# A change to a kernel

A Trainium2 kernel in raw Bass. Each change is traced through the code before it is run; then its result is given, and at the end why.

## The inputs

From the reference program:

~~~python
kernel_name = 'mk_xattn_seq_d1_seqx_r2_4d67ff'
_drawn_inputs = setup_inputs
def setup_inputs(seed: int=0):
    np.random.seed(seed)
    _w = jnp.asarray
    def _rec_inputs():
        import jax
        import jax.numpy as jnp
        _rk = jax.random.key(seed)
        x = -0.0002928 + 1 * jax.random.normal(jax.random.fold_in(_rk, 1), (8, 224, 512), jnp.float32)
        _lenS = 224 - jax.random.randint(jax.random.fold_in(_rk, 7), (8,), 0, max(1, 224 // 4) + 1, jnp.int32)
        _lenS2 = 750 - jax.random.randint(jax.random.fold_in(_rk, 8), (8,), 0, max(1, 750 // 4) + 1, jnp.int32)
        _ctx_1024P = jax.random.normal(jax.random.fold_in(_rk, 11), (8, 16, 512), jnp.float32)
        _ctx_1024c = jax.random.dirichlet(jax.random.fold_in(_rk, 511), 0.3 * jnp.ones((16,), jnp.float32), (8, 750))
        _ctx_1024t = jnp.einsum('bsk,bkd->bsd', _ctx_1024c, _ctx_1024P)
        _ctx_1024t = _ctx_1024t * jax.lax.rsqrt(jnp.mean(jnp.square(_ctx_1024t)) + 1e-12) * 0.953939
        ctx_1024 = -1.39393e-06 + 0.999914 * (_ctx_1024t + 0.3 * jax.random.normal(jax.random.fold_in(_rk, 611), (8, 750, 512), jnp.float32))
        return (x, ctx_1024)
    x, ctx_1024 = _rec_inputs()
    def _L0_xattn_setup():
        import jax, jax.numpy as jnp
        import numpy as np
        D_MODEL = 512
        HEADS = 16
        D_K = D_MODEL // HEADS
        key = jax.random.key(seed)
        ks = jax.random.split(key, 12)
        B, S = (2, 1024)
        s = 1.0 / np.sqrt(D_MODEL)
        return {'queries': jax.random.normal(ks[0], (B, S, D_MODEL), jnp.float32), 'keys': jax.random.normal(ks[1], (B, S, D_MODEL), jnp.float32), 'values': jax.random.normal(ks[2], (B, S, D_MODEL), jnp.float32), 'Wq': jax.random.normal(ks[3], (D_MODEL, D_MODEL), jnp.float32) * s, 'bq': jnp.zeros((D_MODEL,), jnp.float32), 'Wk': jax.random.normal(ks[4], (D_MODEL, D_MODEL), jnp.float32) * s, 'bk': jnp.zeros((D_MODEL,), jnp.float32), 'Wv': jax.random.normal(ks[5], (D_MODEL, D_MODEL), jnp.float32) * s, 'bv': jnp.zeros((D_MODEL,), jnp.float32), 'Wo': jax.random.normal(ks[6], (D_MODEL, D_MODEL), jnp.float32) * s, 'bo': jnp.zeros((D_MODEL,), jnp.float32), 'gamma': jnp.ones((D_MODEL,), jnp.float32), 'beta': jnp.zeros((D_MODEL,), jnp.float32)}
    _L0_xattn_all = _L0_xattn_setup()
    _L0_xattn_in = {k: v for k, v in _L0_xattn_all.items() if k in ('Wq', 'bq', 'Wk', 'bk', 'Wv', 'bv', 'Wo', 'bo', 'gamma', 'beta')}
    del _L0_xattn_all
    return {'x': x, 'ctx_1024': ctx_1024, 'L0_xattn_Wq': _L0_xattn_in['Wq'], 'L0_xattn_bq': _L0_xattn_in['bq'], 'L0_xattn_Wk': _L0_xattn_in['Wk'], 'L0_xattn_bk': _L0_xattn_in['bk'], 'L0_xattn_Wv': _L0_xattn_in['Wv'], 'L0_xattn_bv': _L0_xattn_in['bv'], 'L0_xattn_Wo': _L0_xattn_in['Wo'], 'L0_xattn_bo': _L0_xattn_in['bo'], 'L0_xattn_gamma': _L0_xattn_in['gamma'], 'L0_xattn_beta': _L0_xattn_in['beta']}
def setup_inputs(seed=0):
    import zlib
    import numpy as np
    out = dict(_drawn_inputs(seed))
    spreads = {'L0_xattn_bq': (0.0, 0.422),
     'L0_xattn_bk': (0.0, 0.8),
     'L0_xattn_bv': (0.0, 0.1),
     'L0_xattn_bo': (0.0, 0.1),
     'L0_xattn_gamma': (1.0, 0.2),
     'L0_xattn_beta': (0.0, 0.1)}
    factors = {}
    for name, (base, spread) in spreads.items():
        noise = np.random.default_rng([zlib.crc32(name.encode()), seed]).standard_normal(out[name].shape)
        drawn = base * np.exp(spread * noise) if base else spread * noise
        out[name] = jnp.asarray(drawn.astype(out[name].dtype))
    for name, factor in factors.items():
        out[name] = (out[name] * factor).astype(out[name].dtype)
    return out
~~~

## The kernel

This version passes the check below. Parts that the changes do not touch are left out, as marked.

~~~python
from contextlib import ExitStack
import concourse.bass as bass
from concourse import mybir
F32 = mybir.dt.float32
F16 = mybir.dt.float16
ALU = mybir.AluOpType
ACT = mybir.ActivationFunctionType
AX = mybir.AxisListType
WSCALE = 16.0
DMA = 16
def build(nc, x, ctx_tokens, Wq, bq, Wk, bk, Wv, bv, Wo, bo, gamma, beta, out):
    B, NQ, D = x.shape
    NK = ctx_tokens.shape[1]
    HEADS = 16
    DK = D // HEADS
    P = 128
    DT = D // P
    QP = NQ // 2
    KT = 6
    KP = NK // KT
    KH = NK // 2
    HG = P // DK
    UNITS = HEADS // HG
    UNIT = 2 * HG
    STEPS = UNIT * UNITS
    LAST = B - 1
    SCORE_SCALE = 1.0 / (WSCALE * WSCALE * float(DK) ** 0.5)
    SPLIT_ROWS = ((0, 0), (1, 0), (0, 1))
    STACK_ROWS = DK * len(SPLIT_ROWS)
    STACK_DMAS = 4
    CT = -(-NK // P)
    CTX_TILES = [slice(P * i, min(P * i + P, NK)) for i in range(CT)]
    X_TILES = [slice(P * i, min(P * i + P, NQ)) for i in range(2)]
    ROW_BLOCK = 16
    NK_PAD = -(-NK // ROW_BLOCK) * ROW_BLOCK
    HALF_TILES = CT // 2
    BANK_COLS = 512
    RING = 2
    PIECES = 3 * HG
    EVEN = (((0, 0, 0),) * 2 + ((2, 0, 0),) * 6) * UNITS
    PIECES_IN = ((0, 0, 0), (0, 0, 0), (1, 1, 1), (1, 0, 0), (1, 1, 0), (1, 1, 1), (1, 0, 0), (1, 1, 0)) * UNITS
    AHEAD, INSIDE, BEHIND = range(3)
    WO_HALF = DT // 2
    WARM_UP = 8
    KEEP_UP = 4
    MAX_SCALE = 1024.0
    NU = B * UNITS
    VECTOR_HEADS = (HG * (NU - 1) - 2, HG * (NU - 1) - 1)
    assert QP * 2 == NQ and KP * KT == NK and UNITS % 2 == 0 and STACK_ROWS + HG <= P and KT == 6
    assert all(sum(sum(n) for n in PIECES_IN[i:i + UNIT]) == PIECES for i in range(0, STEPS, UNIT))
    VISIT = 1
    OWN = {0: ("K", 2, 1), 2: ("Q", 2), 4: ("K", 3, 1), 5: ("V", 3), 7: ("V", 4), 8: ("Q", 3), 10: ("V", 5)}
    NEXT = {12: ("K", 0, 0), 13: ("K", 1, 0), 15: ("V", 0), 16: ("V", 1), 21: ("K", 0, 1), 23: ("K", 1, 1), 24: ("Q", 0),
            26: ("Q", 1), 28: ("V", 2), 29: ("K", 2, 0), 31: ("K", 3, 0)}
    SPLIT = {1: (("ctxT", 0), ("ctxT", 1)), 2: (("ctxT", 2),), 9: (("ctxT", 3), ("ctxT", 4)), 10: (("ctxT", 5),),
             17: (("xT", 0), ("xT", 1))}
    SPLIT_ORDER = [t for s in sorted(SPLIT) for t in SPLIT[s]]
    SPLIT_SLOTS = 4
    FIRST_READERS = (("K", 0, 0), ("K", 0, 1), ("Q", 0))
    LAST_READERS = {("ctxT", 2): ("V", 3), ("ctxT", 3): ("V", 4), ("ctxT", 4): ("V", 5), ("ctxT", 5): ("V", 5),
                    ("xT", 0): ("Q", 3), ("xT", 1): ("Q", 3)}
    OUTPUT = {18: ("O", 0), 20: ("O", 1)}
    FIRST = {1: ("V", 2), 9: ("W", "o", 1), 18: ("W", "o", 2), 20: ("W", "o", 3)}
    LATE = {12: ("V", 0), 13: ("V", 1), 15: ("V", 2)}
    TASK_BANKS = 2
    IN_BANKS = (0, 1, 2, 4, 5, 7)
    VISIT_BANK = IN_BANKS.index(VISIT) % TASK_BANKS
    EARLY = {s: t for s, t in NEXT.items() if t not in LATE.values()}
    EARLY_V = [t[1] for t in NEXT.values() if t[0] == "V"]
    assert all(s % UNIT in IN_BANKS and s % UNIT != VISIT for t in (OWN, NEXT, OUTPUT) for s in t) and len(IN_BANKS) % TASK_BANKS == 0
    assert not OWN.keys() & NEXT.keys() and not (OWN.keys() | NEXT.keys()) & OUTPUT.keys()
    O_STEPS = sorted(OUTPUT)
    SUMS_BEHIND = 2
    STAGES = {**{("attend", k): (2, VISIT) for k in range(KT)}, "sum_keys": (2, SUMS_BEHIND), "copy": (2, 3), ("invert", 0): (2, 4),
              ("invert", 1): (2, 4), "scale": (2, 5), "high": (2, 6), "low": (2, 7)}
    SPREAD = {**{("attend", k): (2, 2 + k) for k in range(KT)}, "sum_keys": (2, 7), "copy": (3, 0), ("invert", 0): (3, 1),
              ("invert", 1): (3, 2), "scale": (3, 3), "high": (3, 4), "low": (3, 5)}
    SPREAD_FROM = NU - UNITS
    TAIL = {NU - 3: {"copy": 0, ("invert", 0): 1, ("invert", 1): 2, "scale": 3, "high": 4, "low": 5},
            NU - 2: {**{("attend", k): max(k, 1) for k in range(KT)}, "sum_keys": 5, "copy": 6, ("invert", 0): 7, ("invert", 1): 8,
                     "scale": 9, "high": 10, "low": 10},
            NU - 1: {"copy": 11, ("invert", 0): 12, ("invert", 1): 13, "scale": 14, "high": 15, "low": 16}}
    HIGH_STEP, LOW_STEP = STAGES["high"][1], STAGES["low"][1]
    GAMMA_STEPS = (3 * UNIT + 2, 3 * UNIT + 5)
    SUM_STEPS = ((1, 4, 0), (1, 5, 1), (1, 7, 2), (2, 0, 3))
    assert UNIT + LOW_STEP < O_STEPS[0] and O_STEPS[1] < 2 * UNIT + HIGH_STEP
    STEP_OF = {t: s for s, t in {**OWN, **NEXT, **OUTPUT}.items()}
    SPLIT_KINDS = ("ctxT", "xT", "K", "Q", "W")
    prologue = [("W", "k", 0), ("ctxT", 0), ("ctxT", 1), ("ctxT", 2), ("xT", 0), ("xT", 1), ("W", "k", 1), ("W", "k", 2),
                ("K", 0, 0), ("K", 1, 0), ("W", "k", 3), ("ctxT", 3), ("ctxT", 4), ("ctxT", 5), ("K", 2, 0), ("W", "q", 0),
                ("W", "q", 1), ("K", 0, 1), ("Q", 0), ("W", "q", 2), ("W", "q", 3), ("K", 1, 1), ("W", "v", 0),
                ("W", "v", 1), ("Q", 1), ("W", "v", 2), ("W", "v", 3), ("K", 3, 0), ("W", "o", 0), ("V", 0), ("V", 1)]
    PRO = len(prologue)
    PRO_BIASES = prologue.index(("K", 0, 0))
    def prologue_inputs(t):
        if t[0] not in "KQV":
            return []
        found = [("W", "v", f) for f in range(DT)] if t[0] == "V" else [("W", t[0].lower(), t[1])]
        return found + inputs_of(t)
    def tasks_of(b):
        known = isinstance(b, int)
        found = dict(OWN) if not known or b < B else {}
        found.update(NEXT if not known or b < LAST - 1 else EARLY if b == LAST - 1 else LATE if b == LAST else {})
        found.update(OUTPUT if not known or b > 0 else FIRST)
        return found
    def is_last(u):
        return isinstance(u, int) and u == NU - 1
    def vector_sums(n):
        return isinstance(n, int) and n in VECTOR_HEADS
    def sums_on_gpsimd(n):
        return n - sum(i < n for i in VECTOR_HEADS) if isinstance(n, int) else n
    def has_next(b):
        return not isinstance(b, int) or b < LAST
    def for_next(b, s):
        return s in NEXT and has_next(b)
    def has_output(b):
        return OUTPUT.items() <= tasks_of(b).items()
    def iteration_tasks(b):
        found, splits = {}, 0
        for place, (s, t) in enumerate(sorted(tasks_of(b).items())):
            found[s] = (t, place, splits)
            splits += t[0] in SPLIT_KINDS
        return found
    def tasks_before(b):
        if isinstance(b, int):
            return PRO + sum(len(tasks_of(i)) for i in range(b))
        return PRO + len(FIRST) - len(OUTPUT) + (len(OWN) + len(NEXT) + len(OUTPUT)) * b
    def splits_before(b):
        found = prologue + ([] if isinstance(b, int) and b == 0 else list(FIRST.values()))
        return len([t for t in found if t[0] in SPLIT_KINDS]) + len([t for t in {**OWN, **NEXT}.values() if t[0] in SPLIT_KINDS]) * b
    def inputs_of(t):
        if t[0] == "Q":
            return [("xT", 0), ("xT", 1)]
        first, n = (KP * t[1], KP) if t[0] == "V" else (KH * t[2], KH)
        return [("ctxT", i) for i in range(first // P, (first + n - 1) // P + 1)]
    def split_place(t):
        return SPLIT_ORDER.index(t), SPLIT_ORDER.index(t) % SPLIT_SLOTS
    def slot_before(t):
        n, slot = split_place(t)
        same = [i for i in range(len(SPLIT_ORDER)) if i % SPLIT_SLOTS == slot]
        at = same.index(n)
        return (SPLIT_ORDER[same[at - 1]], 0) if at else (SPLIT_ORDER[same[-1]], 1)
    def rows_of(t):
        tokens = (CTX_TILES if t[0] == "ctxT" else X_TILES)[t[1]]
        return tokens.stop - tokens.start
    def batch_of(t, s, b):
        return b - 1 if s in OUTPUT else b + 1 if for_next(b, s) else b
    def saved_by(b, step):
        found = sorted(tasks_of(b))
        if step < 0:
            return -1 if step < -1 and not (isinstance(b, int) and b == 0) else 0
        return sum(s <= step for s in found)
    def user_before(s):
        i = IN_BANKS.index(s % UNIT) - TASK_BANKS
        return s - s % UNIT + IN_BANKS[i] - (UNIT if i < 0 else 0)
    with ExitStack() as stack:
        def sb(name, shape, dt=F32):
            return stack.enter_context(nc.sbuf_tensor(name, shape, dt))
        def psum(name, shape):
            return stack.enter_context(nc.psum_tensor(name, shape, F32))
        def sem(name):
            return stack.enter_context(nc.semaphore(name))
        ps_scores = psum("ps_scores", [P, RING, 2 * BANK_COLS])
        ps_scoresT = psum("ps_scoresT", [P, 2, 512])
        ps_task = psum("ps_task", [P, TASK_BANKS, BANK_COLS])
# ... lines 166 to 168 left out
        PRO_BANKS = len(pro_banks)
        SUMS = 256
# ... lines 171 to 174 left out
        ctxT = sb("ctxT", [P, 2, DT, NK_PAD], F16)
        xT = sb("xT", [P, 2, DT, NQ], F16)
        KQ = NK + NQ
# ... lines 178 to 212 left out
        stacked = [[sem(f"stacked{g}_{h}") for h in range(HG)] for g in range(UNITS)]
        stacked_by_pool = [sem(f"stacked_by_pool{h}") for h in range(HG)]
        stored = sem("stored")
        scores_ready, maxima_turned, scoresT_ready = sem("scores_ready"), sem("maxima_turned"), sem("scoresT_ready")
        task_ready, attn_ready, sums_ready = sem("task_ready"), sem("attn_ready"), sem("sums_ready")
        maxima_saved, probs_ready, attn_copied = sem("maxima_saved"), sem("probs_ready"), sem("attn_copied")
        high_saved, attn_high_saved = sem("high_saved"), sem("attn_high_saved")
        top_ready, task_saved = sem("top_ready"), sem("task_saved")
        top_zero = sem("top_zero")
        recip_ready, attn_scaled, attn_low_saved = sem("recip_ready"), sem("attn_scaled"), sem("attn_low_saved")
        last_sums_ready, last_ready = sem("last_sums_ready"), sem("last_ready")
        stats_ready, mean_ready, centered, bias_ready = sem("stats_ready"), sem("mean_ready"), sem("centered"), sem("bias_ready")
        ones_ready, ident_zero, ident_ready = sem("ones_ready"), sem("ident_zero"), sem("ident_ready")
# ... lines 226 to 230 left out
        def need(eng, s, value):
            if not isinstance(value, int) or value > 0:
                eng.wait_ge(s, value)
        def dram(t, b):
            return t[b] if isinstance(b, int) else t[bass.ds(b, 1)].rearrange("a t d -> (a t) d")
        def batches(iteration):
            for b in range(B + 1):
                iteration(b, b % 2)
        def unit_before(b, g, back):
            u = UNITS * b + g - back
            return u if not isinstance(u, int) or 0 <= u < NU else None
        def due(stage, b, s):
            if isinstance(b, int) and b == B:
                return [(u, u % UNITS) for u in TAIL if TAIL[u].get(stage) == s]
            found = []
            for stages in (STAGES, SPREAD):
                back, at = stages[stage]
                u = unit_before(b, s // UNIT, back)
                spread = isinstance(u, int) and u >= SPREAD_FROM
                if s % UNIT == at and u is not None and spread == (stages is SPREAD):
                    found.append((u, (s // UNIT - back) % UNITS))
            return found
        def head_and_tiles(u, piece):
            if is_last(u):
                return piece % HG, piece // HG
            return piece // 3, piece % 3
        def has_step(b, s):
            return not isinstance(b, int) or 0 <= STEPS * b + s < STEPS * B
        def task_bank(b, s):
            if isinstance(b, int) and b == B:
                return ps_task[:, O_STEPS.index(s)]
            if isinstance(b, int) and b == LAST and s >= 2 * UNIT:
                return ps_task[:, 1 - VISIT_BANK]
            return ps_task[:, IN_BANKS.index(s % UNIT) % TASK_BANKS]
        def to_save(b, s):
            at, of = (s - 1, b) if s else (STEPS - 1, b - 1)
            if isinstance(of, int) and of < 0 or at not in tasks_of(of):
                return None
            t, place, splits = iteration_tasks(of)[at]
            return t, tasks_before(of) + place, splits_before(of) + splits, task_bank(of, at), batch_of(t, at, of), for_next(of, at)
# ... lines 271 to 275 left out
            at = user_before(s)
            tasks = tasks_of(b)
            while at >= 0 and at not in tasks and at % UNIT != VISIT:
                at = user_before(at)
            return unit_before(b, at // UNIT, 2) if at >= 0 and at % UNIT == VISIT else None
        def pieces_of(b, s, *places):
            table = EVEN if isinstance(b, int) and (b == B or b == LAST and s >= UNIT) else PIECES_IN
            first = sum(sum(n) for n in table[s - s % UNIT:s])
            return [first + i for place in places for i in range(sum(table[s][:place]), sum(table[s][:place + 1]))]
        def split_views(t, bank, part):
            kind = t[0]
            if kind in ("ctxT", "xT"):
                tokens, of = (CTX_TILES, ctxT) if kind == "ctxT" else (X_TILES, xT)
                n = rows_of(t)
                return of[:, part, :, tokens[t[1]]], bank[:, 0:DT * n].rearrange("p (k t) -> p k t", k=DT), None
            if kind == "W":
                return wT[t[1]][:, part, :, P * t[2]:P * t[2] + P], bank[:, :].rearrange("p (k f) -> p k f", k=DT), None
            g = t[1]
            if kind == "K":
                return parts[:, g, part, KH * t[2]:KH * t[2] + KH], bank[:, 0:KH], bias16["k"][:, g:g + 1]
            return parts[:, g, 1 - part, Qc], bank[:, 0:NQ], bias16["q"][:, g:g + 1]
        def ctx_home(b, half):
            return ctx_in_first if isinstance(b, int) and b == 0 and half == 1 else ctx_in
        def tokens_in(t, batch):
            return ctx_home(batch, t[1] // HALF_TILES)[:, t[1] % HALF_TILES] if t[0] == "ctxT" else x_in[:, t[1]]
        def padded_rows(t):
            return -(-rows_of(t) // ROW_BLOCK) * ROW_BLOCK
        def tokens_turned(t):
            of = ctxT if t[0] == "ctxT" else xT
            start = P * t[1]
            return of[:, :, :, start:start + padded_rows(t)]
# ... lines 307 to 318 left out
        def _(sp):
# ... lines 320 to 327 left out
            def load_x(b):
                for i, rows_of_x in enumerate(X_TILES):
                    sp.dma_start(x_in[0:rows_of(("xT", i)), i], dram(x, b)[rows_of_x]).then_inc(x_loaded, DMA)
            def turn(t):
                sp.dma_start_transpose(tokens_turned(t),
                                       token_parts[0:padded_rows(t), split_place(t)[1]].rearrange("p a d -> p (a d)")).then_inc(turned[t], DMA)
            def load_resid(b):
                sp.dma_start(resid[0:QP], dram(x, b).rearrange("(q p) d -> p q d", p=QP)).then_inc(resid_loaded, DMA)
            def store(b, q):
                sp.dma_start(dram(out, b).rearrange("(q p) d -> p q d", p=QP)[:, q], y[0:QP, q]).then_inc(stored, DMA)
            def load_w(w, W):
                sp.dma_start(w_in[:, "qkv".index(w)], W.rearrange("(t p) d -> p t d", p=P)).then_inc(w_loaded[w][0], DMA)
            def load_wo_half(half):
                rows_in = Wo[P * WO_HALF * half:P * WO_HALF * (half + 1)].rearrange("(t p) d -> p t d", p=P)
                sp.dma_start(wo_in[half], rows_in).then_inc(wo_loaded[half], DMA)
            def load_wk_rows(f):
                sp.dma_start(w_in[:, "qkv".index("k"), f], Wk[P * f:P * f + P]).then_inc(w_loaded["k"][f], DMA)
# ... lines 345 to 364 left out
            def iteration(b, parity):
                tasks = iteration_tasks(b)
                before = tasks_before(b)
                def after(*kinds):
                    return before + max(tasks[STEP_OF[t]][1] for t in kinds) + 1
                moved_readers = max((place + 1 for s, (t, place, _) in tasks.items() if isinstance(b, int) and b == 0 and s in FIRST and t[0] == "V"), default=0)
                def wait_split(t):
                    sp.wait_ge(token_low_saved, len(SPLIT_ORDER) * b + split_place(t)[0] + 1)
                def turn_when_free(t):
                    sp.wait_ge(task_ready, after(LAST_READERS[t]) if t in LAST_READERS else before + moved_readers)
                    sp.sem_inc(split_seen, 1)
                    wait_split(t)
                    sp.sem_inc(split_seen, 1)
                    turn(t)
                def store_half(q):
                    if isinstance(b, int) and b == B:
                        sp.wait_ge(last_ready, q + 1)
                    else:
                        sp.wait_ge(y_ready, 2 * (b - 1) + q + 1)
                    store(b - 1, q)
                more_loads = has_next(b) and not (isinstance(b, int) and b == LAST - 1)
                def fill(g, *kinds):
                    sp.wait_ge(task_saved, after(*kinds))
                    fill_stack(sp, g, stacked[g])
                if has_next(b):
                    for i in range(2):
                        turn_when_free(("ctxT", i))
                    wait_split(("ctxT", 2))
                    load_ctx(b + 1, 1)
                    turn_when_free(("ctxT", 2))
                if 0 in tasks:
                    fill(2, ("K", 2, 1), ("Q", 2))
                if has_next(b):
                    for i in range(3, CT):
                        turn_when_free(("ctxT", i))
                    if more_loads:
                        load_ctx(b + 2, 0)
                if 0 in tasks:
                    fill(3, ("K", 3, 1), ("Q", 3))
                if has_next(b):
                    for i in range(2):
                        turn_when_free(("xT", i))
                    if more_loads:
                        load_x(b + 2)
                    fill(0, ("K", 0, 0), ("K", 0, 1), ("Q", 0))
                if has_output(b):
                    for q in range(2):
                        store_half(q)
                if has_next(b):
                    fill(1, ("K", 1, 0), ("K", 1, 1), ("Q", 1))
                if has_output(b) and has_step(b, 0):
                    sp.wait_ge(stored, 2 * DMA * b)
                    load_resid(b)
# ... lines 418 to 420 left out
        def _(pe):
# ... lines 422 to 498 left out
            def scores_keymajor(u, g, piece):
                h, j = head_and_tiles(u, piece)
                if piece == 0:
                    pe.wait_ge(maxima_saved, u + 1)
                elif piece == 1:
                    need(pe, probs_ready, PIECES * u)
                else:
                    pe.wait_ge(probs_ready, PIECES * u + piece - 1)
                for i in range(2):
                    k = 2 * j + i
                    last = nc.tensor.matmul(ps_scoresT[0:KP, piece % 2, NQ * i:NQ * i + NQ],
                                            stacks[:, g, h, KP * k:KP * k + KP], stacks[:, g, h, Qc],
                                            start=True, stop=True)
                last.then_inc(scoresT_ready, 1)
            def attend(u, g, k, batch, of_batch):
                if k == 0:
                    pe.wait_ge(probs_ready, PIECES * (u + 1))
                    if isinstance(u, int) and u >= SPREAD_FROM:
                        pe.wait_ge(attn_copied, u)
                if g == 0 and k not in EARLY_V:
                    place = next(place for t, place, _ in iteration_tasks(batch).values() if t == ("V", k))
                    pe.wait_ge(task_saved, tasks_before(batch) + place + 1)
                for h in range(HG):
                    c = DK * h
                    last = nc.tensor.matmul(ps_attn[c:c + DK, 0:NQ], v[of_batch][0:KP, k, P * g + c:P * g + c + DK],
                                            probsT[0:KP, g % 2, h, k, :], start=(k == 0), stop=(k == KT - 1),
                                            tile_position=(0, c))
                last.then_inc(attn_ready, 1)
            def attend_last(k):
                u, g = NU - 1, UNITS - 1
                pe.wait_ge(probs_ready, PIECES * u + HG * (k // 2 + 1))
                for bank, signal in ((0, attn_ready), (1, sums_ready)):
# ... lines 531 to 536 left out
                    if bank == 0 or k == KT - 1:
                        last.then_inc(signal, 1)
            def sum_keys(u, g):
                pe.wait_ge(head_sums_ready, sums_on_gpsimd(HG * (u + 1)))
                if isinstance(u, int):
                    need(pe, last_sums_ready, sum(n < HG * (u + 1) for n in VECTOR_HEADS))
                for h in range(HG):
                    c = DK * h
                    last = nc.tensor.matmul(ps_attn[c:c + DK, SUMS:SUMS + NQ], ones[0:KP, :], head_sums[0:KP, g % 2, h, :],
                                            start=True, stop=True, tile_position=(0, c))
                last.then_inc(sums_ready, 1)
# ... lines 548 to 550 left out
            for n, t in enumerate(prologue):
                if n >= PRO_BANKS:
                    pe.wait_ge(task_saved, n - PRO_BANKS + 1)
                if n == PRO_BIASES:
                    pe.wait_ge(bias_loaded, 3 * DMA)
                    nc.tensor.transpose(ps_scoresT[:, 0, 0:3 * DT], bias_rows[:], ident[0:3 * DT, 0:3 * DT]).then_inc(bias_turned, 1)
                if t[0] in "KQV":
                    pe.wait_ge(task_saved, max(prologue.index(i) for i in prologue_inputs(t)) + 1)
                task(t, n, pro_banks[n % PRO_BANKS], 0)
                if n == 0:
                    for _ in range(KEEP_UP):
                        nc.tensor.matmul(ps_scoresT[:, 0, 0:P], ident[:], ident[:], start=True, stop=True)
            pe.wait_ge(task_saved, max(n for n in range(PRO) if n % PRO_BANKS < len(score_banks)) + 1)
            pe.wait_ge(pick_ready, 1)
            pe.wait_ge(ones_ready, 1)
            scores(0, 0)
            def iteration(b, parity):
                tasks = iteration_tasks(b)
                before = tasks_before(b)
                for s in range(STEPS):
                    g = s // UNIT
                    if has_step(b, s + 1):
                        scores((s + 1) % STEPS, b if s < STEPS - 1 else b + 1)
                    u = unit_before(b, g, 1)
                    if u is not None:
                        if s % UNIT == 0:
                            turn_maxima(u, (g - 1) % UNITS)
                        for piece in pieces_of(b, s, AHEAD):
                            scores_keymajor(u, (g - 1) % UNITS, piece)
                    if due(("attend", 0), b, s) and not (isinstance(b, int) and b == B):
                        pe.wait_ge(task_saved, before + saved_by(b, s - TASK_BANKS))
                    for k in range(KT):
                        for u, g_u in due(("attend", k), b, s):
                            attend(u, g_u, k, b if g >= 2 else b - 1, parity if g >= 2 else 1 - parity)
                    if s % UNIT != SUMS_BEHIND:
                        for u, g_u in due("sum_keys", b, s):
                            sum_keys(u, g_u)
                    if isinstance(b, int) and b == B:
                        for k in range(KT):
                            if s == 4 + k:
                                attend_last(k)
                    if s in tasks:
                        t, place, _ = tasks[s]
                        alone = isinstance(b, int) and b == LAST and s >= 2 * UNIT
                        pe.wait_ge(task_saved, before + (saved_by(b, s - 1 if alone else user_before(s)) if not (isinstance(b, int) and b == B) else 0))
                        if t in FIRST_READERS:
                            for i in inputs_of(t):
                                pe.wait_ge(turned[i], DMA * batch_of(t, s, b))
                        visited = visit_before(b, s)
                        if visited is not None:
                            pe.wait_ge(attn_copied, visited + 1)
                        if isinstance(b, int) and b == B:
                            project_output(t[1], task_bank(b, s), [UNITS - 1], b - 1).then_inc(task_ready, 1)
                        else:
                            u = unit_before(b, g, 1)
                            inside = [(u, (g - 1) % UNITS, piece) for piece in pieces_of(b, s, INSIDE)] if u is not None else []
                            task(t, before + place, task_bank(b, s), batch_of(t, s, b), inside)
                    u = unit_before(b, g, 1)
                    if u is not None:
                        for piece in pieces_of(b, s, *((BEHIND,) if s in tasks else (INSIDE, BEHIND))):
                            scores_keymajor(u, (g - 1) % UNITS, piece)
                    if s % UNIT == SUMS_BEHIND:
                        for u, g_u in due("sum_keys", b, s):
                            sum_keys(u, g_u)
                    if isinstance(b, int) and b == B and s == 2 * UNIT - 1:
                        pe.wait_ge(task_saved, before)
                        pe.wait_ge(attn_copied, NU - 1)
                        for at, (t, _, _) in tasks.items():
                            project_output(t[1], task_bank(b, at), range(UNITS - 1), b - 1)
            batches(iteration)
        @block.scalar
        def _(act):
            def high_part(t, n, bank):
                if t[0] not in SPLIT_KINDS:
                    return
                act.wait_ge(task_ready, n + 1)
                dst, src, b16 = split_views(t, bank, 0)
                if b16 is not None:
                    nc.scalar.activation(dst, src, ACT.Identity, bias=b16).then_inc(high_saved, 1)
                else:
                    nc.scalar.activation(dst, src, ACT.Copy, scale=WSCALE if t[0] == "W" else 1.0).then_inc(high_saved, 1)
            def token_high(t, batch):
                if t[0] == "ctxT":
# ... lines 634 to 638 left out
                rows_in = slice(0, padded_rows(t))
                nc.scalar.copy(token_parts[rows_in, split_place(t)[1], 0], tokens_in(t, batch)[rows_in]).then_inc(token_high_saved, 1)
            def save_maxima(u, g):
                act.wait_ge(maxima_turned, u + 1)
                nc.scalar.activation(stacks[STACK_ROWS:STACK_ROWS + HG, g, :, Qc],
                                     ps_scoresT[0:HG, 0:1, 0:NQ].broadcast_to([HG, HG, NQ]),
                                     ACT.Copy, scale=1.0 / MAX_SCALE).then_inc(maxima_saved, 1)
            def exp(u, g, piece):
# ... lines 647 to 651 left out
                nc.scalar.activation(probsT[0:KP, g % 2, h, 2 * j:2 * j + 2, :].rearrange("p k q -> p (k q)"),
                                     ps_scoresT[0:KP, piece % 2, 0:2 * NQ], ACT.Exp, scale=SCORE_SCALE).then_inc(probs_ready, 1)
            def copy_attn(u):
                act.wait_ge(sums_ready, u + 1)
                need(act, attn_low_saved, u)
                source = (ps_attn if not is_last(u) else ps_scores[:, 0]).rearrange("p (a q) -> p a q", a=2)
                nc.scalar.copy(attn_sums[:], source[:, :, 0:NQ]).then_inc(attn_copied, 1)
            def center(q, batch):
                act.wait_ge(mean_ready, 2 * batch + q + 1)
                nc.scalar.activation(y[0:QP, q], y[0:QP, q], ACT.Identity, bias=mean_var[0:QP, q, 0:1],
                                     scale=-1.0).then_inc(centered, 1)
            def attn_high(u, g, task_n):
                act.wait_ge(attn_scaled, u + 1)
                if task_n is not None:
                    act.wait_ge(task_ready, task_n)
                nc.scalar.activation(attn_parts[:, 0, g, :], attn, ACT.Identity,
                                     bias=bias16["v"][:, g:g + 1]).then_inc(attn_high_saved, 1)
            for n, t in enumerate(prologue):
                if n == PRO_BIASES:
                    act.wait_ge(bias_ready, 3)
                high_part(t, n, pro_banks[n % PRO_BANKS])
            def iteration(b, parity):
                tasks = iteration_tasks(b)
                before = tasks_before(b)
                for s in range(STEPS):
                    g = s // UNIT
                    saved = to_save(b, s)
                    if saved is not None:
                        t, n, _, bank, _, _ = saved
                        high_part(t, n, bank)
                    for u, _ in due("copy", b, s):
                        copy_attn(u)
                    u = unit_before(b, g, 1)
                    if u is not None:
                        if s % UNIT == 0:
                            save_maxima(u, (g - 1) % UNITS)
                        for piece in pieces_of(b, s, AHEAD, INSIDE):
                            exp(u, (g - 1) % UNITS, piece)
                    if has_next(b):
                        for t in SPLIT.get(s, ()):
                            token_high(t, b + 1)
                    for u, g_u in due("high", b, s):
                        after_o = before + tasks[O_STEPS[1]][1] + 1 if g_u == 0 and has_output(b) else None
                        attn_high(u, g_u, after_o)
                    if has_output(b) and s - 3 in O_STEPS:
                        center(O_STEPS.index(s - 3), b - 1)
                    u = unit_before(b, g, 1)
                    if u is not None:
                        for piece in pieces_of(b, s, BEHIND):
                            exp(u, (g - 1) % UNITS, piece)
            batches(iteration)
        @block.vector
        def _(dve):
            def save_task(t, n, splits, bank, batch, parity):
                kind = t[0]
                if kind in SPLIT_KINDS:
                    dst, src, b16 = split_views(t, bank, 1)
                    high = split_views(t, bank, 0)[0]
                    dve.wait_ge(high_saved, splits + 1)
                    if kind == "W":
                        nc.vector.scalar_tensor_tensor(dst, src, WSCALE, high, ALU.mult, ALU.subtract).then_inc(task_saved, 1)
                    elif b16 is not None:
                        nc.vector.scalar_tensor_tensor(dst, src, b16, high, ALU.add, ALU.subtract).then_inc(task_saved, 1)
                    else:
                        nc.vector.tensor_tensor(dst, src, high, ALU.subtract).then_inc(task_saved, 1)
                elif kind == "V":
                    dve.wait_ge(task_ready, n + 1)
                    nc.vector.tensor_copy(v[parity][0:KP, t[1]], bank[0:KP, :]).then_inc(task_saved, 1)
                else:
                    q = t[1]
                    dve.wait_ge(task_ready, n + 1)
                    if q == 0:
                        dve.wait_ge(resid_ready, 2 * (batch + 1))
                    nc.vector.scalar_tensor_tensor(y[0:QP, q], bank[0:QP, :], 1.0 / (WSCALE * WSCALE), resid[0:QP, q],
                                                   ALU.mult, ALU.add).then_inc(task_saved, 1)
                    dve.wait_ge(task_saved, n + 1)
                    nc.vector.bn_stats(stats[0:QP, q], y[0:QP, q]).then_inc(stats_ready, 1)
            def token_low(t, batch):
                dve.wait_ge(token_high_saved, len(SPLIT_ORDER) * (batch - 1) + split_place(t)[0] + 1)
                rows_in, slot = slice(0, padded_rows(t)), split_place(t)[1]
                nc.vector.tensor_tensor(token_parts[rows_in, slot, 1], tokens_in(t, batch)[rows_in], token_parts[rows_in, slot, 0],
                                        ALU.subtract).then_inc(token_low_saved, 1)
            def mean_of(q):
                nc.vector.bn_aggr(mean_var[0:QP, q], stats[0:QP, q]).then_inc(mean_ready, 1)
            def times_gamma(q, batch):
                dve.wait_ge(centered, 2 * batch + q + 1)
                dve.wait_ge(rstd_ready, 2 * batch + q + 1)
                nc.vector.scalar_tensor_tensor(y[0:QP, q], y[0:QP, q], rstd[0:QP, q:q + 1], rows["gamma"][0:QP],
                                               ALU.mult, ALU.mult).then_inc(y_scaled, 1)
            def last_beta(q, batch):
                dve.wait_ge(y_scaled, 2 * batch + q + 1)
                nc.vector.tensor_tensor(y[0:QP, q], y[0:QP, q], rows["beta"][0:QP], ALU.add).then_inc(last_ready, 1)
            def row_max(s, T, unit):
                g, h, q = s // UNIT, s % UNIT // 2, s % 2
                if s % UNIT == 0:
                    need(dve, maxima_turned, unit - 1)
                dve.wait_ge(scores_ready, T + 1)
                nc.vector.tensor_reduce(top[0:QP, g % 2, HG * q + h:HG * q + h + 1], ps_scores[0:QP, s % RING, 0:NK],
                                        AX.X, ALU.max).then_inc(top_ready, 1)
            def invert_sums(u, half):
                cols = slice(QP * half, QP * half + QP)
                dve.wait_ge(attn_copied, u + 1)
                nc.vector.reciprocal(recip[:, cols], recip[:, cols]).then_inc(recip_ready, 1)
            def scale_attn(u):
                dve.wait_ge(recip_ready, 2 * (u + 1))
                nc.vector.tensor_tensor(attn, attn, recip, ALU.mult).then_inc(attn_scaled, 1)
            def sum_head(u, g, h):
                dve.wait_ge(probs_ready, PIECES * u + 3 * h + 3)
                nc.vector.tensor_reduce(head_sums[0:KP, g % 2, h, :], probsT[0:KP, g % 2, h].rearrange("p k q -> p q k"),
                                        AX.X, ALU.add).then_inc(last_sums_ready, 1)
            def attn_low(u, g):
                dve.wait_ge(attn_high_saved, u + 1)
                nc.vector.scalar_tensor_tensor(attn_parts[:, 1, g, :], attn, bias16["v"][:, g:g + 1],
                                               attn_parts[:, 0, g, :], ALU.add, ALU.subtract).then_inc(attn_low_saved, 1)
            nc.vector.memset(top[:], 0.0).then_inc(top_zero, 1)
            splits = 0
            for n, t in enumerate(prologue):
                if n == PRO_BIASES:
                    dve.wait_ge(bias_turned, 1)
                    for i, w in enumerate("kqv"):
                        nc.vector.tensor_scalar(bias16[w][:], ps_scoresT[:, 0, DT * i:DT * i + DT], WSCALE, None,
                                                ALU.mult).then_inc(bias_ready, 1)
                    dve.wait_ge(bias_ready, 3)
                save_task(t, n, splits, pro_banks[n % PRO_BANKS], 0, 0)
                splits += t[0] in SPLIT_KINDS
            dve.wait_ge(top_zero, 1)
            row_max(0, 0, 0)
            def iteration(b, parity):
                tasks = iteration_tasks(b)
                before = tasks_before(b)
                for s in range(STEPS):
                    T = STEPS * b + s
                    g = s // UNIT
                    if has_output(b) and s - 2 in O_STEPS:
                        dve.wait_ge(stats_ready, 2 * (b - 1) + O_STEPS.index(s - 2) + 1)
                    saved = to_save(b, s)
                    if saved is not None and saved[0][0] == "V":
                        t, n, splits, bank, batch, of_next = saved
                        save_task(t, n, splits, bank, batch, 1 - parity if of_next and s else parity)
                    if has_step(b, s + 1):
                        row_max((s + 1) % STEPS, T + 1, UNITS * b + (s + 1) // UNIT)
                    if has_output(b) and s - 2 in O_STEPS:
                        mean_of(O_STEPS.index(s - 2))
                    if saved is not None and saved[0][0] != "V":
                        t, n, splits, bank, batch, of_next = saved
                        save_task(t, n, splits, bank, batch, parity)
                    for back, i, h in SUM_STEPS:
                        u = unit_before(b, g, back)
                        if u is not None and s % UNIT == i and vector_sums(HG * u + h):
                            sum_head(u, (g - back) % UNITS, h)
                    for half in range(2):
                        for u, _ in due(("invert", half), b, s):
                            invert_sums(u, half)
                    for u, _ in due("scale", b, s):
                        scale_attn(u)
                    for u, g_u in due("low", b, s):
                        attn_low(u, g_u)
                    if has_next(b):
                        for t in SPLIT.get(s, ()):
                            token_low(t, b + 1)
                    if has_output(b) and s in GAMMA_STEPS:
                        dve.wait_ge(gamma_turned, 1)
                        times_gamma(GAMMA_STEPS.index(s), b - 1)
                        if isinstance(b, int) and b == B:
                            last_beta(GAMMA_STEPS.index(s), b - 1)
            batches(iteration)
        @block.gpsimd
        def _(pool):
# ... lines 820 to 849 left out
            def add_bo(q, batch):
                if q == 0:
                    pool.wait_ge(resid_loaded, DMA * (batch + 1))
                nc.gpsimd.tensor_tensor(resid[0:QP, q], resid[0:QP, q], rows["bo"][0:QP], ALU.add).then_inc(resid_ready, 1)
            def rstd_of(q, batch):
                pool.wait_ge(mean_ready, 2 * batch + q + 1)
                nc.gpsimd.tensor_tensor(var_eps[0:QP, q:q + 1], mean_var[0:QP, q, 1:2], eps[0:QP], ALU.add).then_inc(var_eps_ready, 1)
                pool.wait_ge(var_eps_ready, 2 * batch + q + 1)
                nc.gpsimd.tensor_tensor(rstd[0:QP, q:q + 1], var_eps[0:QP, q:q + 1], minus_half[0:QP], ALU.pow).then_inc(rstd_ready, 1)
            def plus_beta(q, batch):
                pool.wait_ge(y_scaled, 2 * batch + q + 1)
                nc.gpsimd.tensor_tensor(y[0:QP, q], y[0:QP, q], rows["beta"][0:QP], ALU.add).then_inc(y_ready, 1)
            pool.wait_ge(task_saved, prologue.index(("Q", 1)) + 1)
            fill_stack(pool, 1, stacked_by_pool)
            pool.wait_ge(rows_loaded, 3 * DMA)
            nc.gpsimd.tensor_scalar(rows["gamma"][0:QP], rows["gamma"][0:QP], -1.0, None, ALU.mult).then_inc(gamma_turned, 1)
            def iteration(b, parity):
                for s in range(STEPS):
                    g = s // UNIT
                    for back, i, h in SUM_STEPS:
                        u = unit_before(b, g, back)
                        if u is not None and s % UNIT == i and not vector_sums(HG * u + h) and not is_last(u):
                            sum_head(u, (g - back) % UNITS, h)
                    if has_output(b):
                        for q in range(2):
                            if s == 9 + q:
                                add_bo(q, b - 1)
                            if s == O_STEPS[q] + 2:
                                rstd_of(q, b - 1)
                        for q in range(2):
                            if s == GAMMA_STEPS[q] + 1 and not (isinstance(b, int) and b == B):
                                plus_beta(q, b - 1)
            batches(iteration)
_INS = ["x", "ctx_1024", "L0_xattn_Wq", "L0_xattn_bq", "L0_xattn_Wk", "L0_xattn_bk", "L0_xattn_Wv", "L0_xattn_bv",
        "L0_xattn_Wo", "L0_xattn_bo", "L0_xattn_gamma", "L0_xattn_beta"]
def kernel(**inputs):
# ... lines 886 to 890 left out
    for name in _INS:
        a = np.ascontiguousarray(inputs[name])
        arrays[f"in_{name}"] = a
        args.append(nc.dram_tensor(f"in_{name}", a.shape, mybir.dt.from_np(a.dtype), kind="ExternalInput").ap())
    result = nc.dram_tensor("out_y", inputs["x"].shape, F32, kind="ExternalOutput").ap()
# ... lines 896 to 899 left out
~~~

## The check

Each version is built for the chip and then run in the instruction-level simulator with its race detector on. The run must end, and the outputs must be finite and agree with the reference within bounds. A version can fail by a data race, a semaphore race, a deadlock, NaN or inf, wrong values, a read of memory that it has not written, or a refusal by the build. The simulator fills memory that was never written with NaN and refuses most reads of bytes that still belong to an earlier tile.

## Change 1, to the kernel above

~~~diff
--- before.py
+++ after.py
@@ -38,7 +38,7 @@
     RING = 2
     PIECES = 3 * HG
     EVEN = (((0, 0, 0),) * 2 + ((2, 0, 0),) * 6) * UNITS
-    PIECES_IN = ((0, 0, 0), (0, 0, 0), (1, 1, 1), (1, 0, 0), (1, 1, 0), (1, 1, 1), (1, 0, 0), (1, 1, 0)) * UNITS
+    PIECES_IN = ((0, 0, 0), (0, 1, 1), (1, 0, 0), (1, 0, 0), (1, 1, 0), (1, 1, 1), (1, 0, 0), (1, 1, 0)) * UNITS
     AHEAD, INSIDE, BEHIND = range(3)
     WO_HALF = DT // 2
     WARM_UP = 8
@@ -48,19 +48,19 @@
     VECTOR_HEADS = (HG * (NU - 1) - 2, HG * (NU - 1) - 1)
     assert QP * 2 == NQ and KP * KT == NK and UNITS % 2 == 0 and STACK_ROWS + HG <= P and KT == 6
     assert all(sum(sum(n) for n in PIECES_IN[i:i + UNIT]) == PIECES for i in range(0, STEPS, UNIT))
-    VISIT = 1
-    OWN = {0: ("K", 2, 1), 2: ("Q", 2), 4: ("K", 3, 1), 5: ("V", 3), 7: ("V", 4), 8: ("Q", 3), 10: ("V", 5)}
+    VISIT = 2
+    OWN = {0: ("K", 2, 1), 1: ("Q", 2), 4: ("K", 3, 1), 5: ("V", 3), 7: ("V", 4), 8: ("Q", 3), 9: ("V", 5)}
     NEXT = {12: ("K", 0, 0), 13: ("K", 1, 0), 15: ("V", 0), 16: ("V", 1), 21: ("K", 0, 1), 23: ("K", 1, 1), 24: ("Q", 0),
-            26: ("Q", 1), 28: ("V", 2), 29: ("K", 2, 0), 31: ("K", 3, 0)}
-    SPLIT = {1: (("ctxT", 0), ("ctxT", 1)), 2: (("ctxT", 2),), 9: (("ctxT", 3), ("ctxT", 4)), 10: (("ctxT", 5),),
-             17: (("xT", 0), ("xT", 1))}
+            25: ("Q", 1), 28: ("V", 2), 29: ("K", 2, 0), 31: ("K", 3, 0)}
+    SPLIT = {1: (("ctxT", 0),), 2: (("ctxT", 1), ("ctxT", 2)), 10: (("ctxT", 3), ("ctxT", 4), ("ctxT", 5)),
+             18: (("xT", 0), ("xT", 1))}
     SPLIT_ORDER = [t for s in sorted(SPLIT) for t in SPLIT[s]]
     SPLIT_SLOTS = 4
     FIRST_READERS = (("K", 0, 0), ("K", 0, 1), ("Q", 0))
     LAST_READERS = {("ctxT", 2): ("V", 3), ("ctxT", 3): ("V", 4), ("ctxT", 4): ("V", 5), ("ctxT", 5): ("V", 5),
                     ("xT", 0): ("Q", 3), ("xT", 1): ("Q", 3)}
-    OUTPUT = {18: ("O", 0), 20: ("O", 1)}
-    FIRST = {1: ("V", 2), 9: ("W", "o", 1), 18: ("W", "o", 2), 20: ("W", "o", 3)}
+    OUTPUT = {17: ("O", 0), 20: ("O", 1)}
+    FIRST = {2: ("V", 2), 10: ("W", "o", 1), 17: ("W", "o", 2), 20: ("W", "o", 3)}
     LATE = {12: ("V", 0), 13: ("V", 1), 15: ("V", 2)}
     TASK_BANKS = 2
     IN_BANKS = (0, 1, 2, 4, 5, 7)
@@ -70,8 +70,7 @@
     assert all(s % UNIT in IN_BANKS and s % UNIT != VISIT for t in (OWN, NEXT, OUTPUT) for s in t) and len(IN_BANKS) % TASK_BANKS == 0
     assert not OWN.keys() & NEXT.keys() and not (OWN.keys() | NEXT.keys()) & OUTPUT.keys()
     O_STEPS = sorted(OUTPUT)
-    SUMS_BEHIND = 2
-    STAGES = {**{("attend", k): (2, VISIT) for k in range(KT)}, "sum_keys": (2, SUMS_BEHIND), "copy": (2, 3), ("invert", 0): (2, 4),
+    STAGES = {**{("attend", k): (2, VISIT) for k in range(KT)}, "sum_keys": (2, VISIT), "copy": (2, 3), ("invert", 0): (2, 4),
               ("invert", 1): (2, 4), "scale": (2, 5), "high": (2, 6), "low": (2, 7)}
     SPREAD = {**{("attend", k): (2, 2 + k) for k in range(KT)}, "sum_keys": (2, 7), "copy": (3, 0), ("invert", 0): (3, 1),
               ("invert", 1): (3, 2), "scale": (3, 3), "high": (3, 4), "low": (3, 5)}
@@ -216,7 +215,7 @@
         scores_ready, maxima_turned, scoresT_ready = sem("scores_ready"), sem("maxima_turned"), sem("scoresT_ready")
         task_ready, attn_ready, sums_ready = sem("task_ready"), sem("attn_ready"), sem("sums_ready")
         maxima_saved, probs_ready, attn_copied = sem("maxima_saved"), sem("probs_ready"), sem("attn_copied")
-        high_saved, attn_high_saved = sem("high_saved"), sem("attn_high_saved")
+        high_saved, attn_high_saved, v_saved = sem("high_saved"), sem("attn_high_saved"), sem("v_saved")
         top_ready, task_saved = sem("top_ready"), sem("task_saved")
         top_zero = sem("top_zero")
         recip_ready, attn_scaled, attn_low_saved = sem("recip_ready"), sem("attn_scaled"), sem("attn_low_saved")
@@ -279,7 +278,7 @@
                 at = user_before(at)
             return unit_before(b, at // UNIT, 2) if at >= 0 and at % UNIT == VISIT else None
         def pieces_of(b, s, *places):
-            table = EVEN if isinstance(b, int) and (b == B or b == LAST and s >= UNIT) else PIECES_IN
+            table = EVEN if isinstance(b, int) and (b == B or b == LAST and s >= 2 * UNIT) else PIECES_IN
             first = sum(sum(n) for n in table[s - s % UNIT:s])
             return [first + i for place in places for i in range(sum(table[s][:place]), sum(table[s][:place + 1]))]
         def split_views(t, bank, part):
@@ -582,9 +581,8 @@
                     for k in range(KT):
                         for u, g_u in due(("attend", k), b, s):
                             attend(u, g_u, k, b if g >= 2 else b - 1, parity if g >= 2 else 1 - parity)
-                    if s % UNIT != SUMS_BEHIND:
-                        for u, g_u in due("sum_keys", b, s):
-                            sum_keys(u, g_u)
+                    for u, g_u in due("sum_keys", b, s):
+                        sum_keys(u, g_u)
                     if isinstance(b, int) and b == B:
                         for k in range(KT):
                             if s == 4 + k:
@@ -609,9 +607,6 @@
                     if u is not None:
                         for piece in pieces_of(b, s, *((BEHIND,) if s in tasks else (INSIDE, BEHIND))):
                             scores_keymajor(u, (g - 1) % UNITS, piece)
-                    if s % UNIT == SUMS_BEHIND:
-                        for u, g_u in due("sum_keys", b, s):
-                            sum_keys(u, g_u)
                     if isinstance(b, int) and b == B and s == 2 * UNIT - 1:
                         pe.wait_ge(task_saved, before)
                         pe.wait_ge(attn_copied, NU - 1)
@@ -620,10 +615,13 @@
             batches(iteration)
         @block.scalar
         def _(act):
-            def high_part(t, n, bank):
-                if t[0] not in SPLIT_KINDS:
+            def high_part(t, n, bank, parity=0, copy_v=False):
+                if t[0] == "O" or t[0] == "V" and not copy_v:
                     return
                 act.wait_ge(task_ready, n + 1)
+                if t[0] == "V":
+                    nc.scalar.copy(v[parity][0:KP, t[1]], bank[0:KP, :]).then_inc(v_saved, 1)
+                    return
                 dst, src, b16 = split_views(t, bank, 0)
                 if b16 is not None:
                     nc.scalar.activation(dst, src, ACT.Identity, bias=b16).then_inc(high_saved, 1)
@@ -677,8 +675,8 @@
                     g = s // UNIT
                     saved = to_save(b, s)
                     if saved is not None:
-                        t, n, _, bank, _, _ = saved
-                        high_part(t, n, bank)
+                        t, n, _, bank, _, of_next = saved
+                        high_part(t, n, bank, 1 - parity if of_next and s else parity, True)
                     for u, _ in due("copy", b, s):
                         copy_attn(u)
                     u = unit_before(b, g, 1)
@@ -702,7 +700,7 @@
             batches(iteration)
         @block.vector
         def _(dve):
-            def save_task(t, n, splits, bank, batch, parity):
+            def save_task(t, n, splits, bank, batch, parity, v_copied=None):
                 kind = t[0]
                 if kind in SPLIT_KINDS:
                     dst, src, b16 = split_views(t, bank, 1)
@@ -714,6 +712,10 @@
                         nc.vector.scalar_tensor_tensor(dst, src, b16, high, ALU.add, ALU.subtract).then_inc(task_saved, 1)
                     else:
                         nc.vector.tensor_tensor(dst, src, high, ALU.subtract).then_inc(task_saved, 1)
+                elif v_copied is not None:
+                    dve.wait_ge(v_saved, v_copied)
+                    dve.wait_ge(task_saved, n)
+                    dve.sem_inc(task_saved, 1)
                 elif kind == "V":
                     dve.wait_ge(task_ready, n + 1)
                     nc.vector.tensor_copy(v[parity][0:KP, t[1]], bank[0:KP, :]).then_inc(task_saved, 1)
@@ -776,6 +778,9 @@
                 splits += t[0] in SPLIT_KINDS
             dve.wait_ge(top_zero, 1)
             row_max(0, 0, 0)
+            def v_copies(b, s):
+                done = sum(t[0] == "V" for at, t in tasks_of(b).items() if at < s)
+                return sum(t[0] == "V" for i in range(b) for t in tasks_of(i).values()) + done
             def iteration(b, parity):
                 tasks = iteration_tasks(b)
                 before = tasks_before(b)
@@ -785,16 +790,14 @@
                     if has_output(b) and s - 2 in O_STEPS:
                         dve.wait_ge(stats_ready, 2 * (b - 1) + O_STEPS.index(s - 2) + 1)
                     saved = to_save(b, s)
-                    if saved is not None and saved[0][0] == "V":
-                        t, n, splits, bank, batch, of_next = saved
-                        save_task(t, n, splits, bank, batch, 1 - parity if of_next and s else parity)
                     if has_step(b, s + 1):
                         row_max((s + 1) % STEPS, T + 1, UNITS * b + (s + 1) // UNIT)
                     if has_output(b) and s - 2 in O_STEPS:
                         mean_of(O_STEPS.index(s - 2))
-                    if saved is not None and saved[0][0] != "V":
+                    if saved is not None:
                         t, n, splits, bank, batch, of_next = saved
-                        save_task(t, n, splits, bank, batch, parity)
+                        v_copied = None if t[0] != "V" else v_copies(b, s)
+                        save_task(t, n, splits, bank, batch, parity, v_copied)
                     for back, i, h in SUM_STEPS:
                         u = unit_before(b, g, back)
                         if u is not None and s % UNIT == i and vector_sums(HG * u + h):
~~~

### Trace

1. Hunks in order.
 - `PIECES_IN`: pieces per step, `ps_scoresT`/`probsT` timing.
 - `VISIT` 1→2, `OWN`, `NEXT`, `SPLIT`, `OUTPUT`, `FIRST`: steps of tasks, `ps_task` banks, token slots.
 - `SUMS_BEHIND` removed: `sum_keys` moves to the visit step, ahead of the task.
 - New semaphore `v_saved`.
 - `pieces_of`: `EVEN` for batch `LAST` from step 16, not 8.
 - PE loop: one `sum_keys` place instead of two.
 - `high_part`: ACT copies V from `bank` to `v[parity]`.
 - `save_task`: for V, DVE waits and does `sem_inc(task_saved)`.
 - `v_copies`, and one save place after `row_max`.

2. Constants: B=8, STEPS=32, UNIT=8, NU=32. `IN_BANKS.index(2) % 2` gives `VISIT_BANK` 0. Bank 0 belongs to steps 0, 2, 5 mod 8; bank 1 to 1, 4, 7. OWN residues are 0,1,4,5,7,0,1; NEXT 4,5,7,0,5,7,0,1,4,5,7; OUTPUT 1,4. None is 2, so the assert holds. FIRST does use 2 and 10, but it is outside that assert: at b=0, `unit_before(0,0,2)`=-2 and `unit_before(0,1,2)`=-1, both None, so nothing attends there. `UNIT + LOW_STEP`=15 < 17 and 20 < 22 hold. Pieces sum 0+2+1+1+2+3+1+2 = 12.

3. Does the visit overwrite a task not yet saved? The guard is `before + saved_by(b, s - TASK_BANKS)`: for s=2 it is `saved_by(b,0)`, s=10 gives 8, s=18 gives 16, s=26 gives 24. Each is exactly the bank 0 user before the visit. That `ps_attn` lies in bank `VISIT_BANK` is on an omitted line; it is not guessed at further.

4. Does a later visit overwrite sums not yet copied? `attend` waits `attn_copied` only from unit 28. Below that, a bank 0 task intervenes. After visits 2, 10, 18, 26 come tasks 5, 13, 21, 29. `user_before(5)`=2 and `user_before(13)`=10, so the printed end of `visit_before` returns the unit, and PE runs `pe.wait_ge(attn_copied, visited + 1)`. At `LAST-1`, EARLY drops 15, 16, 28 but keeps 13, 21, 29. At `LAST`, LATE keeps 13; unit 28 starts at 18 with `attn_copied` ≥ 28. Held in every batch.

5. Tail. At b=LAST, s≥16, outputs 17 and 20 take `ps_task[:, 1 - VISIT_BANK]`, bank 1, while units 28 and 29 spread through bank 0 at 18–23 and 26–31. The `alone` wait covers all earlier saves. At b=B, O 0 takes bank 0 and O 1 bank 1; at step 15 PE waits `attn_copied` ≥ 31, so unit 30 (copied at step 6) has left bank 0. Unit 31 is read from `ps_scores`. Its low part is step 16, and O 0 now runs at 17: still afterwards.

6. Are task banks still guarded? Step 1: `user_before` = -1, `saved_by`=0, all tasks of the previous batch. Step 9 waits for ≤7, 17 for ≤15, 25 for ≤23. At b=0 step 2 waits for ≤0 and step 5 for ≤2. These match the bank parities.

7. V copied by ACT: which bytes, which counts? `nc.scalar.copy(v[parity][0:KP, t[1]], bank[0:KP, :])` reads fp32 PSUM and writes SBUF, both allowed to ScalarE by the Trainium skill's PSUM page. In the prologue `copy_v` is False and DVE still copies, as `v_copied` is None there. In iterations ACT and DVE use the same `to_save`. Batch 0 has V 3,4,5 at 5,7,9, V 2 at 2, V 0,1 at 15,16, V 2 at 28: seven copies. `v_copies(0,3)` = 1 (step 2 < 3), `v_copies(0,6)` = 2, `v_copies(1,6)` = 7+1 = 8. ACT increments in that order. At LAST the V steps are 5,7,9,12,13,15, and `v_copies(7,16)` counts all six. The parity expression is the removed DVE one, and task 31, the only s=0 case, is a K.

8. Could `dve.sem_inc(task_saved, 1)` run ahead of an older DVE save? The Trainium skill's PSUM page warns that a sequencer increment does not wait for engine instructions in flight. Here `dve.wait_ge(task_saved, n)` precedes it, so all n earlier saves have landed, and `wait_ge(v_saved, v_copied)` makes the ACT write land first. A later save is issued only after the increment. Thus task_saved = n+1 still means tasks 0..n are saved. The warning is answered by those two waits.

9. Readers of v. Unit 4b at step 18 waits `saved_by(b,16)` and, for V 3–5, their place + 1; LATE V 2 at 15 is included. The overwrite of `v[1 - parity]` at 15/16 follows `task_ready` of PE tasks issued after that buffer's last visit at step 10; the Trainium skill's TensorE page has matmuls completing in program order. Ordered both ways.

10. Can the earlier pieces deadlock? Step 1 runs piece 0 inside Q 2 and piece 1 behind it. Piece 0 waits `maxima_saved`, made by ACT at step 0 after `high_part` of task 31 and before anything needing PE step 1. ACT's inside exp at step 1 follows only task 0's high part. Piece 2 at step 2 AHEAD needs `probs_ready` 12u+1, which ACT gives in step 1. `probsT` of the same g%2 was last attended in the previous group. `task` and `exp` are partly omitted.

11. Is `sum_keys` at step 2 too early? It needs head 3, which Pool sums at step 0 of this group from probabilities finished in the last one. Pool's remaining waits (rstd at 19, 22; beta at 27, 30) rest on DVE steps 19, 22, 26, 29, none on a later PE visit. ACT's copy at step 3 waits `sums_ready` from step 2. No cycle.

12. Token order. `SPLIT_ORDER` is still ctx 0–5, x 0–1, so slots and counts are unchanged. ctx 4, 5 at step 10 reuse slots 0, 1, whose turns need only splits of steps 1 and 2 (and at b=0 `moved_readers`=3, the V 2 task). x at 18 reuses slots 2, 3, freed after V 3 (5) and V 4 (7). First readers 12, 21, 24 wait `turned`. Last readers V 5 at 9 and Q 3 at 8 remain last for their tiles: V 5 reads tiles 4–5, and K 3 half 1 ran at 4. `fill` for stack 3 waits Q 3 at 8, after group 0's last piece at 7; stack 1 waits Q 1 at 25, after group 2's pieces.

13. `EVEN` from step 16 at LAST: PE and ACT both call `pieces_of`, and its INSIDE steps 9, 12, 13, 15 all have tasks there. Where a task is missing (LAST-1, step 15) PE issues INSIDE afterwards, in the same order. Output chain: save at 18, stats and mean at 19, center at 20, rstd at 19, gamma at 26: increasing, with no engine waiting on its own later step.

14. Nothing followed to a failure. The riskiest new access is ACT's write of `v` published by DVE's sequencer increment; `dve.wait_ge(v_saved, v_copied)` with `dve.wait_ge(task_saved, n)` closes it. The remaining doubt lies in omitted lines. The forecast is a pass.

Verdict before the run: it passes the check (chance of passing: 83 in 100).

### Result

The version passed the check. It also gave the right result on a Trainium2 chip.

## Why change 1 passed

A near version failed with a data race:

~~~text
PsumBankConflict: PSUM bank conflict (core 0): PE WRITE(ps_task) and the earlier Activation READ(ps_task) both use PSUM bank 7, partitions 0-31, and nothing orders them: the earlier instruction is Activation instruction #125 and engine PE is only synchronized with Activation instructions through #124.
Prior Instruction I-6817 : ACT TensorCopy wait:S[task_ready]>=58 out=[dt.float32@v1_set+2048:[[3072, 125], [1, 512]]] in=[dt.float32@ps_task_set+512:[[1024, 125], [1, 512]]]  update:S[v_saved]++1
[cut]
~~~

From that version to this one (the hunks that bear on the fault; 7 others are left out):

~~~diff
--- before.py
+++ after.py
@@ -86,5 +85,4 @@
     assert UNIT + LOW_STEP < O_STEPS[0] and O_STEPS[1] < 2 * UNIT + HIGH_STEP
     STEP_OF = {t: s for s, t in {**OWN, **NEXT, **OUTPUT}.items()}
-    V_A_BATCH = sum(t[0] == "V" for t in (*OWN.values(), *NEXT.values()))
     SPLIT_KINDS = ("ctxT", "xT", "K", "Q", "W")
     prologue = [("W", "k", 0), ("ctxT", 0), ("ctxT", 1), ("ctxT", 2), ("xT", 0), ("xT", 1), ("W", "k", 1), ("W", "k", 2),
@@ -787,5 +781,5 @@
             def v_copies(b, s):
                 done = sum(t[0] == "V" for at, t in tasks_of(b).items() if at < s)
-                return V_A_BATCH * b + done
+                return sum(t[0] == "V" for i in range(b) for t in tasks_of(i).values()) + done
             def iteration(b, parity):
                 tasks = iteration_tasks(b)
~~~

The riskiest spot is V's new save. ACT's `nc.scalar.copy(v[parity][0:KP, t[1]], bank[0:KP, :])` reads the PSUM bank, but DVE publishes the save with a bare `dve.sem_inc(task_saved, 1)`. The rule, from the code: `task_saved` may rise only after this copy, so `dve.wait_ge(v_saved, v_copied)` must carry the exact running count.

Batch 0 makes seven V copies: OWN three, NEXT three, and FIRST's `("V", 2)`. This version sums `tasks_of(i)` over earlier batches, so batch 1 starts from 7.

The near version returned `V_A_BATCH * b + done`, with V_A_BATCH = 6, one short in batches 1 to 6 (and two over in batch 7, since batch 6 makes only three V copies). The message fits: `task_ready>=58` is task 57, since 31 + 22 = 53 tasks precede batch 1 and place 4 is V 4 at step 7. `v1_set+2048` is slot 4 × 512. That wait asked for 8, which V 3's copy already supplied, while V 4's copy was the ninth. PE's next write to that bank was then not ordered after ACT's read. The message does not name the writing instruction, and the near version's step tables are not printed: by this version's tables the next user of that bank is V 5 at step 9 (its visits, at 2 and 10, use the other bank), while with `VISIT = 1`, as before the change, it would be the visit at step 9, whose first head covers partitions 0-31. The kernel before the change was protected because DVE's own `tensor_copy` carried the `task_saved` increment.

The trace in hindsight. Step 7 decided it: seven copies in batch 0 and `v_copies(1,6)` = 8, with step 8 adding the two waits before the increment. Step 13 is false in "stats and mean at 19": `save_task` issues `bn_stats` at step 18, and only its wait and the mean come at 19. Step 11 is false in "Pool's remaining waits (rstd at 19, 22; beta at 27, 30)": `add_bo` also waits for `resid_loaded` at step 9. Neither changes the finding. Steps 3, 4 and 10 rested partly on left-out lines (`ps_attn`, `visit_before`, `task`, `exp`). The pass settles those doubts for the simulated run; the chip's right result is reported separately.

To carry over. When a copy moves to another engine and its completion is republished through a counted wait, recount the increments per batch, including first and last batches whose task tables differ, because a target one short lets an earlier copy satisfy the wait.
